# A change to a kernel

A Trainium2 kernel in raw Bass. Each change is traced through the code before it is run; then its result is given, and at the end why.

## The inputs

The reference program's inputs, by name, type and shape:

~~~text
x: float32 [6250, 256]
src: int32 [100000]
dst: int32 [100000]
edge_type_16: int32 [100000]
L0_gnn_relvectors: float32 [16, 256]
L0_gnn_w_ih: float32 [768, 256]
L0_gnn_w_hh: float32 [768, 256]
L0_gnn_b_ih: float32 [768]
L0_gnn_b_hh: float32 [768]
L0_ffn_sW1: float32 [256, 256]
L0_ffn_sb1: float32 [256]
L0_ffn_sW2: float32 [256, 128]
L0_ffn_sb2: float32 [128]
L0_ffn_sW3: float32 [128, 256]
L0_ffn_sb3: float32 [256]
L0_ffn_eW1: float32 [4, 256, 128]
L0_ffn_eb1: float32 [4, 128]
L0_ffn_eW2: float32 [4, 128, 64]
L0_ffn_eb2: float32 [4, 64]
L0_ffn_eW3: float32 [4, 64, 256]
L0_ffn_eb3: float32 [4, 256]
L0_ffn_gW: float32 [256, 4]
L0_ffn_gb: float32 [4]
L1_gnn_W: float32 [256, 256]
L1_gnn_b: float32 [256]
L1_ffn_Wr: float32 [256, 8]
L1_ffn_br: float32 [8]
L1_ffn_ln_g: float32 [8, 256]
L1_ffn_ln_b: float32 [8, 256]
L1_ffn_W1: float32 [8, 256, 1024]
L1_ffn_b1: float32 [8, 1024]
L1_ffn_W2: float32 [8, 1024, 256]
L1_ffn_b2: float32 [8, 256]
~~~

## The kernel

This version passes the check below. Parts that the changes do not touch are left out, as marked.

~~~python
from contextlib import ExitStack
import concourse.bass as bass
from concourse import mybir
F32 = mybir.dt.float32
BF16 = mybir.dt.bfloat16
I32 = mybir.dt.int32
ALU = mybir.AluOpType
ACT = mybir.ActivationFunctionType
AX = mybir.AxisListType.X
ds = bass.ds
P = 128
N = 6250
D = 256
C = D // P
NE = 100000
RELS = 16
NT = (N + P - 1) // P
NPAD = NT * P
GW = 4
GROUPS = NT // GW
W = GW * P
# ... lines 22 to 27 stand in the diff
EPS = 1e-5
H = 1024
HC = H // P
E0 = 4
E1 = 8
TT = 256
SUB = TT // P
CAP = NPAD + TT
RW = D + 1
CREDIT = 1
LOOP = "the loop's bounds and the edge windows keep it inside"
def program(nc, a, out):
    assert NT == GROUPS * GW + 1 and EP * EJ * P >= NE
    def narrow(value, low, high):
        return nc.s_assert_within(value, low, high, skip_runtime_bounds_check_because=LOOP)
    with ExitStack() as ctx:
        def sem(name):
            return ctx.enter_context(nc.semaphore(name))
        def sb(name, shape, dt, where=None):
            return (where or ctx).enter_context(nc.sbuf_tensor(name, shape, dt))
        bank = [ctx.enter_context(nc.psum_tensor(f"bank{i}", [P, 512], F32)) for i in range(8)]
        table1 = nc.dram_tensor("table1", (NPAD, PARTS * D), BF16).ap()
        table2 = nc.dram_tensor("table2", (NPAD, PARTS * D), BF16).ap()
# ... lines 51 to 57 left out
        zeros = sb("zeros", [P, W], F32)
        inv_deg = sb("inv_deg", [P, NT], F32)
        row_wt = sb("row_wt", [P, NT * 2], F32)
        place = sb("place", [P, NT * 2], I32)
        filler = sb("filler", [P, SUB, RW], F32)
        lists = sb("lists", [1, 3 * E1 + 1], I32)
        ts_idx = sb("ts_idx", [P, GW, E1], F32)
        def x_cols(first, count):
            return x_res[:, ds(first * D, count * D)]
        graph = ctx.enter_context(ExitStack())
        dstT = sb("dstT", [P, KCOLS], F32, graph)
# ... lines 69 to 82 stand in the diff
        stdev = sb("stdev", [P, GW], F32, graph)
        rstd = sb("rstd", [P, GW], F32, graph)
        part = sb("part", [P, GW, PARTS * D], BF16, graph)
        rest = sb("rest", [P, 2, 2, D], F32, graph)
        ln_mean = sb("ln_mean", [P, NT], F32, graph)
        ln_rstd = sb("ln_rstd", [P, NT], F32, graph)
        t0 = sb("t0", [P, C, W], F32, graph)
# ... lines 90 to 95 left out
        def settled(eng):
            eng.sem_inc(waits_passed, 1)
        class Chain:
            def __init__(self, eng, name, per):
                self.eng, self.sem, self.per = eng, sem(name), per
            def begin(self, round_):
                base = round_ * self.per
                self.base, self.n = base if isinstance(base, int) else self.eng.snap(base), 0
            def link(self, instruction):
                self.n += 1
                instruction.then_inc(self.sem, 1)
                self.eng.wait_ge(self.sem, self.base + self.n)
            def end(self):
                assert self.n <= self.per, self.n
                if self.n < self.per:
                    self.eng.sem_inc(self.sem, self.per - self.n)
        def ln_stats(dve, chain, var_ready, std_ready, g, w):
            settled(dve)
# ... lines 114 to 116 left out
            settled(dve)
# ... lines 118 to 133 left out
        layer0 = graph.enter_context(ExitStack())
# ... lines 135 to 140 left out
        relvec = wt("relvec", [RELS, D])
# ... lines 142 to 194 left out
        with nc.Block() as block:
            @block.sync
            def _(sp):
# ... lines 198 to 210 left out
                sp.sem_inc(s_left, CREDIT)
                def store(g, w):
                    sp.wait_ge(s_lo, CREDIT + 2 * g + (2 if w > 1 else 1))
                    sp.dma_start(table1[ds(g * W, w * P), :].rearrange("(t p) d -> p t d", p=P),
                                 part[:, 0:w, :]).then_inc(s_out, 16)
                    sp.wait_ge(s_out, 16 * g + 16)
                    sp.sem_inc(s_left, 1)
# ... lines 218 to 221 left out
            def _(pool):
                nc.gpsimd.iota(iw[0][:, :], pattern=[[1, P]], base=0, channel_multiplier=0).then_inc(iotas, 1)
                nc.gpsimd.iota(iw[1][:, :], pattern=[[P, NT]], base=0, channel_multiplier=0).then_inc(iotas, 1)
                nc.gpsimd.iota(iw[2][:, :], pattern=[[P, NT], [0, EJ]], base=0, channel_multiplier=0).then_inc(iotas, 1)
                nc.gpsimd.iota(iw[3][:, :], pattern=[[1, EJ]], base=0, channel_multiplier=EJ).then_inc(iotas, 1)
                nc.gpsimd.iota(iw[4][:, :], pattern=[[0, GW], [1, E1]], base=0, channel_multiplier=0).then_inc(iotas, 1)
# ... lines 228 to 234 left out
                nc.gpsimd.memset(zeros[:, :], 0.0).then_inc(consts_ready, 1)
                nc.gpsimd.memset(eps[:, :], EPS).then_inc(consts_ready, 1)
                pool.wait_ge(consts_ready, 4)
                nc.gpsimd.affine_select(out=ident[:, :], in_=ident[:, :], compare_op=ALU.not_equal, fill=1.0,
                                        base=0, pattern=[[-1, P]], channel_multiplier=1).then_inc(consts_ready, 1)
                nc.gpsimd.affine_select(out=ustrict[:, :], in_=ones[:, :], compare_op=ALU.is_gt, fill=0.0,
                                        base=0, pattern=[[1, P]], channel_multiplier=-1).then_inc(consts_ready, 1)
            @block.scalar
            def _(act):
                n = 0
                def load(dst, src):
                    nonlocal n
                    n += 1
                    act.dma_start(dst, src, allow_slow_non_contiguous=True).then_inc(loads_done, 16)
# ... lines 249 to 273 left out
                def group(g, w):
                    ln_sqrt(act, s_var, s_std, g, w)
                    for half in range((w + 1) // 2):
# ... lines 277 to 279 left out
                        act.wait_ge(s_left, g + CREDIT)
                        nc.scalar.activation(part[:, lo:lo + k, 0:D], h4[:, lo:lo + k, :],
                                             ACT.Copy).then_inc(s_hi, 1)
                    for half in range((w + 1) // 2):
# ... lines 284 to 286 left out
                        nc.scalar.activation(part[:, lo:lo + k, D:2 * D], rest[:, half, 0:k, :],
                                             ACT.Copy).then_inc(s_mid, 1)
                    for half in range((w + 1) // 2):
# ... lines 290 to 292 left out
                        nc.scalar.activation(part[:, lo:lo + k, 2 * D:3 * D], rest[:, half, 0:k, :],
                                             ACT.Copy).then_inc(s_lo, 1)
                act.wait_ge(consts_ready, 4)
                act.sem_inc(s_mid, CREDIT)
                act.sem_inc(s_lo, CREDIT)
                with act.Fori(0, GROUPS) as g:
                    group(g, GW)
                group(GROUPS, 1)
                act.wait_ge(loads_done, 16 * n)
            @block.vector
            def _(dve):
# ... lines 304 to 309 left out
                nc.vector.memset(dstT[:, CHUNKS:KCOLS], -1.0)
                nc.vector.memset(typeT[:, CHUNKS:KCOLS], 0.0)
                nc.vector.memset(srcT[:, CHUNKS:KCOLS], 0)
                dve.wait_ge(iotas, 5)
                nc.vector.tensor_copy(iota_row[:, :], iw[0][:, :])
# ... lines 315 to 318 left out
                chain.link(nc.vector.tensor_scalar(kidx[:, :], iw[3][:, :], 1.0, None, ALU.add))
# ... lines 320 to 327 left out
                chain.link(nc.vector.tensor_tensor(pad, pad, edge_f[0][0:EP, :], ALU.add))
                chain.link(nc.vector.tensor_reduce(bmm[0:EP, 1, :], pad.rearrange("p (j e) -> p j e", e=P), AX, ALU.min))
                top = bmm[0:EP, 0, :].unsqueeze(1).to_broadcast([EP, NT, EJ])
                low = bmm[0:EP, 1, :].unsqueeze(1).to_broadcast([EP, NT, EJ])
                nc.vector.tensor_tensor(ov[0:EP], top, wlow[0:EP], ALU.is_ge)
                chain.link(nc.vector.scalar_tensor_tensor(ov2[0:EP], wlow[0:EP], float(P), low, ALU.add, ALU.is_gt))
                chain.link(nc.vector.tensor_tensor(ov[0:EP], ov[0:EP], ov2[0:EP], ALU.mult))
                kb = kmb[0:EP, :].unsqueeze(1).to_broadcast([EP, NT, EJ])
                kp = kidx[0:EP, :].unsqueeze(1).to_broadcast([EP, NT, EJ])
# ... lines 337 to 340 left out
                for n in range(3):
                    dst = (dstT, srcT, typeT)[n]
                    view = dst[:, 0:CHUNKS].rearrange("p (k j) -> p j k", j=EJ)
# ... lines 344 to 353 left out
                chain.link(nc.vector.tensor_scalar(col[0:NT, 3:4], col[0:NT, 0:1], BIG, None, ALU.add))
                chain.link(nc.vector.tensor_scalar(col[0:NT, 4:5], col[0:NT, 2:3], 1.0, None, ALU.subtract))
                chain.link(nc.vector.tensor_tensor(col[0:NT, 5:6], col[0:NT, 3:4], col[0:NT, 4:5], ALU.min))
                chain.link(nc.vector.tensor_tensor(col[0:NT, 6:7], col[0:NT, 2:3], col[0:NT, 5:6], ALU.subtract))
                chain.link(nc.vector.tensor_scalar(coli[0:NT, 0:1], col[0:NT, 6:7], float(U - 1), None, ALU.add))
                chain.link(nc.vector.tensor_single_scalar(coli[0:NT, 1:2], coli[0:NT, 0:1], U.bit_length() - 1,
# ... lines 360 to 366 stand in the diff
                        for j0 in range(0, blocks, 4):
                            k = min(4, blocks - j0)
                            turned += 1
                            dve.wait_ge(raw_turned, turned)
                            nc.vector.tensor_copy(dst[:, c, j0 * P:(j0 + k) * P],
                                                  bank[(turned - 1) % 6][:, 0:k * P]).then_inc(raw_copied, 1)
                dve.wait_ge(loads_done, 16 * weights["loads"])
                chain.link(nc.vector.tensor_tensor(brz[:, :], bih[:, 0:4], bhh[:, 0:4], ALU.add))
# ... lines 375 to 378 left out
                def group(g, w):
                    chain.begin(g)
                    ln_stats(dve, chain, s_var, s_std, g, w)
                    nc.vector.tensor_copy(ln_mean[:, ds(g * GW, w)], mean_var[:, 0:w, 0])
                    nc.vector.tensor_copy(ln_rstd[:, ds(g * GW, w)], rstd[:, 0:w])
                    dve.wait_ge(s_mid, CREDIT + 2 * g)
                    ln_apply(g, w).then_inc(s_h, 1)
                    dve.wait_ge(s_h, g + 1)
                    for half in range((w + 1) // 2):
                        k, lo = min(2, w - 2 * half), 2 * half
                        dve.wait_ge(s_hi, 2 * g + half + 1)
                        dve.wait_ge(s_lo, CREDIT + 2 * g)
                        nc.vector.tensor_tensor(rest[:, half, 0:k, :], h4[:, lo:lo + k, :],
                                                part[:, lo:lo + k, 0:D], ALU.subtract).then_inc(s_r1, 1)
                    for half in range((w + 1) // 2):
                        k, lo = min(2, w - 2 * half), 2 * half
                        dve.wait_ge(s_mid, CREDIT + 2 * g + half + 1)
                        nc.vector.tensor_tensor(rest[:, half, 0:k, :], rest[:, half, 0:k, :],
                                                part[:, lo:lo + k, D:2 * D], ALU.subtract).then_inc(s_r2, 1)
                    chain.end()
                with dve.Fori(0, GROUPS) as g:
                    group(g, GW)
                group(GROUPS, 1)
            @block.tensor
            def _(pe):
# ... lines 404 to 426 left out
                for n, blocks in enumerate((6, 6, 2)):
                    for c in range(C):
                        for j0 in range(0, blocks, 4):
                            k = min(4, blocks - j0)
                            if turned >= 6:
                                pe.wait_ge(raw_copied, turned - 5)
                            for j in range(k):
                                last = nc.tensor.transpose(bank[turned % 6][:, j * P:(j + 1) * P],
                                                           wraw[n][:, j0 + j, c * P:(c + 1) * P], ident[:, :])
                            last.then_inc(raw_turned, 1)
                            turned += 1
        setup.close()
# ... lines 439 to 446 stand in the diff
        def window_values(eng, t):
            first = eng.value_load(windows[0:1, ds(t, 1)], min_val=0, max_val=CHUNKS - 1)
# ... lines 449 to 495 stand in the diff
            if not (isinstance(g, int) and g == 0 and i < 2):
                pe.wait_ge(q.evacuated, g * GW + i - 1)
            pe_window(pe, q, g * GW + i, bank[6 + i % 2])
        def router_buffers(name, where):
            f = {k: sb(f"{name}_{k}", [P, GW, E1], F32, where) for k in ("lg", "ex", "p", "c", "eq1", "eq2", "p2")}
            f.update({k: sb(f"{name}_{k}", [P, GW], F32, where) for k in ("m", "m1", "m2", "i", "s", "w1", "w2", "e")})
            return f
        def router_logits(f, chain, logits, w, experts):
# ... lines 504 to 506 left out
            m = f["m"][:, 0:w].unsqueeze(2).to_broadcast([P, w, experts])
            return nc.vector.tensor_tensor(lg, lg, m, ALU.subtract)
        def router_choice(f, chain, w, experts):
            def wide(v):
                return v[:, 0:w].unsqueeze(2).to_broadcast([P, w, experts])
            ex, p, c, eq1, eq2, p2 = (f[k][:, 0:w, 0:experts] for k in ("ex", "p", "c", "eq1", "eq2", "p2"))
            index = ts_idx[:, 0:w, 0:experts]
            chain.link(nc.vector.tensor_reduce(f["s"][:, 0:w], ex, AX, ALU.add))
            chain.link(nc.vector.reciprocal(f["s"][:, 0:w], f["s"][:, 0:w]))
            chain.link(nc.vector.tensor_tensor(p, ex, wide(f["s"]), ALU.mult))
            for source, m, eq in ((p, f["m1"], eq1), (p2, f["m2"], eq2)):
                chain.link(nc.vector.tensor_reduce(m[:, 0:w], source, AX, ALU.max))
                chain.link(nc.vector.tensor_tensor(c, source, wide(m), ALU.not_equal))
                chain.link(nc.vector.scalar_tensor_tensor(c, c, 16.0, index, ALU.mult, ALU.add))
                chain.link(nc.vector.tensor_reduce(f["i"][:, 0:w], c, AX, ALU.min))
                chain.link(nc.vector.tensor_tensor(eq, index, wide(f["i"]), ALU.is_equal))
                if eq is eq1:
                    chain.link(nc.vector.scalar_tensor_tensor(p2, eq1, -4.0, p, ALU.mult, ALU.add))
        hT = t0
        red4 = sb("red4", [P, GW, D + RELS], F32, layer0)
        ctT = sb("ctT", [RELS, W], F32, layer0)
        redT = sb("redT", [P, C, W], F32, layer0)
        rT = sb("rT", [P, C, W], F32, layer0)
        zT = sb("zT", [P, C, W], F32, layer0)
        tT = sb("tT", [P, C, W], F32, layer0)
        nT = sb("nT", [P, C, W], F32, layer0)
        a1T = sb("a1T", [P, 6, W], F32, layer0)
        a2T = sb("a2T", [P, 3, W], F32, layer0)
        gate5 = sb("gate5", [P, GW, E1], F32, layer0)
        gT = sb("gT", [E0 + 1, W], F32, layer0)
        deg = sb("deg", [P, GW], F32, layer0)
        f0 = router_buffers("f0", layer0)
        q1 = Gather("g1", table1, True)
# ... lines 540 to 546 stand in the diff
        L2_BANKS = (3, 4, 0)
        def halves(w):
            return [(half, 2 * half, min(2, w - 2 * half)) for half in range((w + 1) // 2)]
        def pe_d1(pe, g, w):
            n = w * P
            pe.wait_ge(S["h4_ready"], g + 1)
            pe.wait_ge(S["hi_done"], CREDIT + 2 * g)
            pe.wait_ge(S["r1_done"], CREDIT + 2 * g)
# ... lines 555 to 558 left out
            pe.wait_ge(q1.evacuated, g * GW + w)
            for i in range(w):
                last = nc.tensor.transpose(bank[2][0:RELS, i * P:(i + 1) * P], red4[:, i, D:D + RELS], ident[:, :])
# ... lines 562 to 638 left out
        def pe_d4(pe, g, w):
# ... lines 640 to 657 left out
            turn(g, w, 1, 5, "h2_ready", "h2T_ps", pe)
            pe.wait_ge(S["h2T_sb"], g + 1)
            for half, lo, k in halves(w):
# ... lines 661 to 666 left out
                last.then_inc(S["xt_ps"], 1)
        def act_d1(act, g, w):
# ... lines 669 to 674 left out
            nc.scalar.activation(ctT[:, 0:n], bank[2][0:RELS, 0:n], ACT.Copy).then_inc(S["ct_sb"], 1)
# ... lines 676 to 706 left out
            nc.scalar.activation(f0["ex"][:, 0:w, 0:E0], f0["lg"][:, 0:w, 0:E0], ACT.Exp).then_inc(S["ex_ready"], 1)
            act.wait_ge(S["mm_ready"], g + 1)
            nc.scalar.activation(f0["e"][:, 0:w], f0["m"][:, 0:w], ACT.Exp).then_inc(S["em_ready"], 1)
        def act_d4(act, g, w):
            n = w * P
            act.wait_ge(S["gT_ps"], g + 1)
# ... lines 713 to 719 stand in the diff
                                     bank[3 + half][:, 0:k * D].rearrange("p (t d) -> p t d", d=D),
                                     ACT.Copy).then_inc(S["hi_done"], 1)
            for half, lo, k in halves(w):
                act.wait_ge(S["r1_done"], CREDIT + 2 * g + half + 1)
                nc.scalar.activation(part[:, lo:lo + k, D:2 * D], rest[:, half, 0:k, :],
                                     ACT.Copy).then_inc(S["mid_done"], 1)
            for half, lo, k in halves(w):
# ... lines 727 to 732 stand in the diff
            dve.wait_ge(S["h2T_ps"], CREDIT + g)
            for i in range(w):
                t = g * GW + i
                last = nc.vector.tensor_scalar(h4[:, i, :], x_cols(t, 1), ln_mean[:, ds(t, 1)], ln_rstd[:, ds(t, 1)],
                                               ALU.subtract, ALU.mult)
            last.then_inc(S["h4_ready"], 1)
            dve.wait_ge(q1.evacuated, g * GW + w)
            chain.link(nc.vector.tensor_reduce(deg[:, 0:w], red4[:, 0:w, D:D + RELS], AX, ALU.add))
            chain.link(nc.vector.tensor_scalar(deg[:, 0:w], deg[:, 0:w], 1.0, None, ALU.add))
            nc.vector.reciprocal(inv_deg[:, ds(g * GW, w)], deg[:, 0:w])
# ... lines 743 to 746 left out
            for c in range(C):
# ... lines 748 to 750 left out
                nc.vector.scalar_tensor_tensor(tT[:, c, 0:n], bank[b_hn][:, 0:n], bhh[:, 4 + c:5 + c], rT[:, c, 0:n],
                                               ALU.add, ALU.mult).then_inc(S["t1_done"], 1)
                dve.wait_ge(S["t1_done"], 2 * g + c + 1)
                dve.wait_ge(S["in_ps"], 2 * g + c + 1)
                nc.vector.tensor_tensor(tT[:, c, 0:n], tT[:, c, 0:n], bank[b_in][:, 0:n],
                                        ALU.add).then_inc(S["t2_done"], 1)
            for c in range(C):
# ... lines 758 to 760 left out
                nc.vector.tensor_tensor(nT[:, c, 0:n], nT[:, c, 0:n], tT[:, c, 0:n], ALU.add).then_inc(S["hnew"], 1)
        def dve_d2(dve, chain, g, w):
            dve.wait_ge(S["back_ps"], g + 1)
            for half, lo, k in halves(w):
                xs = x_cols(g * GW + lo, k)
                last = nc.vector.tensor_tensor(xs, xs, bank[3 + half][:, 0:k * D], ALU.add)
# ... lines 767 to 769 left out
        def dve_d3(dve, chain, g, w):
# ... lines 771 to 777 left out
            chain.link(nc.vector.tensor_scalar(w1, e, 1.0, None, ALU.add))
# ... lines 779 to 781 left out
            wide = [v.unsqueeze(2).to_broadcast([P, w, E0]) for v in (w1, w2)]
# ... lines 783 to 785 left out
            chain.link(nc.vector.tensor_tensor(gate5[:, 0:w, 0:E0], eq1, eq2, ALU.add))
            dve.sem_inc(S["gates_ready"], 1)
        def dve_d4(dve, chain, g, w):
            for i in range(w):
# ... lines 790 to 792 left out
                chain.link(nc.vector.tensor_tensor(xs, xs, b_s[:, 0:D], ALU.add))
                for e in range(E0):
                    b = (b_02, b_13)[e % 2][:, (e // 2) * D:(e // 2 + 1) * D]
                    last = nc.vector.scalar_tensor_tensor(xs, b, gate5[:, i, e:e + 1], xs, ALU.mult, ALU.add)
# ... lines 797 to 799 left out
                if w < GW:
                    dve.sem_inc(S["comb_done"], GW - w)
            dve.wait_ge(S["comb_done"], GW * g + GW)
            ln_stats(dve, chain, S["x2_var"], S["x2_std"], g, w)
            ln_apply(g, w).then_inc(S["h2_ready"], 1)
            for half, lo, k in halves(w):
                dve.wait_ge(S["hi_done"], CREDIT + 2 * g + half + 1)
                dve.wait_ge(S["lo_done"], CREDIT + 2 * g)
                nc.vector.tensor_tensor(rest[:, half, 0:k, :], bank[3 + half][:, 0:k * D].rearrange("p (t d) -> p t d", d=D),
                                        part[:, lo:lo + k, 0:D], ALU.subtract).then_inc(S["r1_done"], 1)
            for half, lo, k in halves(w):
                dve.wait_ge(S["mid_done"], 2 * g + half + 1)
                nc.vector.tensor_tensor(rest[:, half, 0:k, :], rest[:, half, 0:k, :],
                                        part[:, lo:lo + k, D:2 * D], ALU.subtract).then_inc(S["r2_done"], 1)
            chain.end()
        def evacuate1(dve, g, i):
# ... lines 816 to 818 left out
            dve.wait_ge(q1.done, t + 1)
            nc.vector.tensor_copy(red4[:, i, :], bank[6 + i % 2][:, 0:D + RELS]).then_inc(q1.evacuated, 1)
        def run_graph(eng, gather, steps):
            for i in range(GW):
                gather(0, i)
            with eng.Fori(1, GROUPS) as g:
                for i in range(GW):
                    steps[i](g - 1, GW)
                    gather(g, i)
            for i in range(GW):
                steps[i](GROUPS - 1, GW)
                if i == 0:
                    gather(GROUPS, 0)
            for i in range(GW):
                steps[i](GROUPS, 1)
# ... lines 834 to 844 stand in the diff
            @block.scalar
# ... lines 846 to 853 stand in the diff
                dve.sem_inc(S["r1_done"], CREDIT)
                def gather(g, i):
                    dve_window(dve, q1, g * GW + i)
                    evacuate1(dve, g, i)
                run_graph(dve, gather,
# ... lines 859 to 874 stand in the diff
        total = sb("total", [P, GW, E1], F32, graph)
        region = sb("region", [P, E1], F32, graph)
        count = sb("count", [P, E1], F32, graph)
        pos_f = sb("pos_f", [P, GW, 2], F32, graph)
        pos = sb("pos", [P, 2 * GW], I32, graph)
# ... lines 880 to 886 stand in the diff
            pe.wait_ge(R["xn_ready"], g + 1)
            for c in range(C):
                for i in range(w):
                    last = nc.tensor.transpose(bank[c][:, i * P:(i + 1) * P], xr[:, i, 0, c * P:(c + 1) * P],
                                               ident[:, :])
            last.then_inc(R["xnT_ps"], 1)
            pe.wait_ge(R["xnT_sb"], g + 1)
# ... lines 894 to 900 left out
            last.then_inc(R["logit_ps"], 1)
        def pe_e2(pe, g, w):
            flat = chosen[:, 0:w, :].rearrange("p t e -> p (t e)")
            pe.wait_ge(R["chosen_ready"], g + 1)
            nc.tensor.matmul(bank[3][:, 0:w * E1], ustrict[:, :], flat, start=True, stop=True)
            nc.tensor.matmul(bank[4][:, 0:w * E1], ones[:, :], flat, start=True, stop=True).then_inc(R["rank_ps"], 1)
        def act_e1(act, g, w):
            n = w * P
            ln_sqrt(act, R["var"], R["std"], g, w)
            act.wait_ge(R["xnT_ps"], g + 1)
            for c in range(C):
                last = nc.scalar.activation(t0[:, c, 0:n], bank[c][:, 0:n], ACT.Copy)
            last.then_inc(R["xnT_sb"], 1)
            act.wait_ge(R["lg_ready"], g + 1)
            nc.scalar.activation(f1["ex"][:, 0:w, :], f1["lg"][:, 0:w, :], ACT.Exp).then_inc(R["ex_ready"], 1)
        def dve_e1(dve, chain, g, w):
# ... lines 917 to 923 stand in the diff
                    nc.vector.tensor_scalar(xr[:, i, s_, 0:D], x_cols(t, 1), mean_var[:, i, 0:1], rstd[:, i:i + 1],
                                            ALU.subtract, ALU.mult)
            last = nc.vector.tensor_copy(xr[:, 0:w, :, D:RW].bitcast(I32),
                                         place[:, ds(g * GW * 2, w * 2)].rearrange("p (t s a) -> p t s a", s=2, a=1))
            last.then_inc(R["xn_ready"], 1)
            dve.wait_ge(R["logit_ps"], g + 1)
            router_logits(f1, chain, bank[2][:, 0:w * E1], w, E1).then_inc(R["lg_ready"], 1)
        def dve_e2(dve, chain, g, w):
            dve.wait_ge(R["ex_ready"], g + 1)
            router_choice(f1, chain, w, E1)
            m1, m2, s = (f1[k][:, 0:w] for k in ("m1", "m2", "s"))
            chain.link(nc.vector.tensor_tensor(s, m1, m2, ALU.add))
            chain.link(nc.vector.reciprocal(s, s))
            wts = row_wt[:, ds(g * GW * 2, w * 2)].rearrange("p (t s) -> p t s", s=2)
# ... lines 938 to 940 left out
            nc.vector.tensor_tensor(chosen[:, 0:w, :], eq[0], eq[1], ALU.add).then_inc(R["chosen_ready"], 1)
            dve.wait_ge(R["rank_ps"], g + 1)
            nc.vector.tensor_copy(rank[:, 0:w, :], bank[3][:, 0:w * E1].rearrange("p (t e) -> p t e", e=E1))
            chain.link(nc.vector.tensor_copy(total[:, 0:w, :], bank[4][:, 0:w * E1].rearrange("p (t e) -> p t e", e=E1)))
            for i in range(w):
                nc.vector.tensor_tensor(rank[:, i, :], rank[:, i, :], count[:, :], ALU.add)
                chain.link(nc.vector.tensor_tensor(count[:, :], count[:, :], total[:, i, :], ALU.add))
            for s_ in range(2):
                chain.link(nc.vector.tensor_tensor(eq[s_], eq[s_], rank[:, 0:w, :], ALU.mult))
                chain.link(nc.vector.tensor_reduce(pos_f[:, 0:w, s_], eq[s_], AX, ALU.add))
            flat = pos_f[:, 0:w, :].rearrange("p t s -> p (t s)")
            nc.vector.tensor_copy(pos[:, 0:2 * w], flat).then_inc(R["pos_ready"], 1)
            chain.end()
        def evacuate2(dve, g, i):
            t = g * GW + i
            dve.wait_ge(q2.done, t + 1)
            xs = x_cols(t, 1)
            nc.vector.scalar_tensor_tensor(xs, bank[6 + i % 2][:, 0:D], inv_deg[:, ds(t, 1)], xs,
                                           ALU.mult, ALU.add).then_inc(q2.evacuated, 1)
        def scatter(pool, g, w):
            pool.wait_ge(R["pos_ready"], g + 1)
            settled(pool)
            for i in range(w):
                for s_ in range(2):
                    nc.gpsimd.indirect_dma_start(
                        out=routed, out_offset=bass.IndirectOffsetOnAxis(pos[:, 2 * i + s_:2 * i + s_ + 1], axis=0),
                        in_=xr[:, i, s_, :], in_offset=None).then_inc(R["scattered"], 16)
        ROWS_SCATTERED = 16 * 2 * GW
        def nothing(g, w):
            return None
# ... lines 971 to 988 stand in the diff
            def _(act):
                run_graph(act, lambda g, i: None, [lambda g, w: act_e1(act, g, w), nothing, nothing, nothing])
            @block.vector
            def _(dve):
                start = Chain(dve, "count_chain", 32)
                start.begin(0)
                start.link(nc.vector.tensor_scalar(region[:, :], ts_idx[:, 0, :], float(CAP), None, ALU.mult))
                start.link(nc.vector.tensor_copy(count[:, :], region[:, :]))
                chain = Chain(dve, "layer1_chain", 64)
                def gather(g, i):
                    dve_window(dve, q2, g * GW + i)
                    evacuate2(dve, g, i)
                run_graph(dve, gather, [lambda g, w: dve_e1(dve, chain, g, w), lambda g, w: dve_e2(dve, chain, g, w),
                                        nothing, nothing])
                rows_i, tiles_i = lists[0:1, 0:E1], lists[0:1, E1:2 * E1]
                start.link(nc.vector.tensor_tensor(rows_i, count[0:1, :], region[0:1, :], ALU.subtract))
                start.link(nc.vector.tensor_scalar(tiles_i, rows_i, float(TT - 1), float(TT), ALU.add, ALU.max))
                start.link(nc.vector.tensor_single_scalar(tiles_i, tiles_i, TT.bit_length() - 1, ALU.arith_shift_right))
                start.link(nc.vector.memset(lists[0:1, 2 * E1:2 * E1 + 1], 0))
                for e in range(E1):
                    start.link(nc.vector.tensor_tensor(lists[0:1, 2 * E1 + e + 1:2 * E1 + e + 2],
                                                       lists[0:1, 2 * E1 + e:2 * E1 + e + 1],
                                                       lists[0:1, E1 + e:E1 + e + 1], ALU.add))
        graph.close()
# ... lines 1013 to 1019 left out
        to = sb("to", [P, SUB], I32, ffn)
# ... lines 1021 to 1024 left out
        names = "tail_done to_ready xs_loaded xs_turned xeT_ready g1_ps gelu_done y_ps y_ready y_out expert_done".split()
        X = {n: sem("x_" + n) for n in names}
        WLOADS = 6
        def expert_tiles(eng, body, before_expert=None):
            with eng.Fori(0, E1 // 2) as pair:
                for b in range(2):
# ... lines 1031 to 1033 left out
                    tiles = eng.value_load(lists[0:1, ds(e + E1, 1)], min_val=1, max_val=NPAD // TT + 1)
                    first = eng.value_load(lists[0:1, ds(e + 2 * E1, 1)], min_val=0, max_val=E1 * (NPAD // TT + 1))
                    with eng.Fori(0, tiles) as j:
                        body(b, e, j, eng.snap(first + j))
        with nc.Block() as block:
            @block.sync
            def _(sp):
                with sp.Fori(0, E1) as e:
                    rows_ = sp.value_load(lists[0:1, ds(e, 1)], min_val=0, max_val=NPAD)
                    at = narrow(rows_ + e * CAP, 0, E1 * CAP - TT)
                    sp.dma_start(routed[ds(at, TT), :].rearrange("(p s) d -> p s d", p=P),
                                 filler[:, :, :]).then_inc(X["tail_done"], 16)
                sp.wait_ge(X["tail_done"], 16 * E1)
                def load(b, e, j, n):
                    sp.wait_ge(X["xs_turned"], n + CREDIT)
                    sp.wait_ge(X["to_ready"], n + CREDIT)
                    at = narrow(e * CAP + j * TT, 0, E1 * CAP - TT)
                    sp.dma_start(xs[:, :, :],
                                 routed[ds(at, TT), :].rearrange("(p s) d -> p s d", p=P)).then_inc(X["xs_loaded"], 16)
                expert_tiles(sp, load)
            @block.gpsimd
            def _(pool):
                def load_expert(b, e):
                    loads = ((W1[b][:, :, :], a["L1_ffn_W1"][ds(e, 1), :, :].rearrange("a (c p) h -> p (a c) h", p=P)),
                             (W2[b][:, :, :], a["L1_ffn_W2"][ds(e, 1), :, :].rearrange("a (c p) h -> p (a c) h", p=P)),
                             (b1[b][:, :], a["L1_ffn_b1"][ds(e, 1), :].rearrange("a (c p) -> p (a c)", p=P)),
                             (b2[b][:, :], a["L1_ffn_b2"][ds(e, 1), :]),
# ... lines 1061 to 1063 left out
                    for dst, src in loads:
                        pool.dma_start(dst, src, allow_slow_non_contiguous=True).then_inc(w_loaded[b], 16)
# ... lines 1066 to 1070 left out
                def next_expert(b, e):
                    pool.wait_ge(X["expert_done"], e + CREDIT)
# ... lines 1073 to 1079 left out
                def store(b, e, j, n):
                    for s in range(SUB):
                        pool.wait_ge(X["y_ready"], CREDIT + SUB * n + s + 1)
                        settled(pool)
                        nc.gpsimd.indirect_dma_start(
                            out=results, out_offset=bass.IndirectOffsetOnAxis(to[:, s:s + 1], axis=0),
                            in_=ys[:, s, :], in_offset=None).then_inc(X["y_out"], 16)
# ... lines 1087 to 1090 left out
            def _(pe):
                def weights_here(b, e):
                    pe.wait_ge(w_loaded[b], (e - b) * (8 * WLOADS) + 16 * WLOADS)
                def tile(b, e, j, n):
                    pe.wait_ge(X["xs_loaded"], n * 16 + 16)
                    pe.wait_ge(X["xeT_ready"], n + CREDIT)
# ... lines 1097 to 1102 left out
                    pe.wait_ge(X["xeT_ready"], CREDIT + n + 1)
# ... lines 1104 to 1112 left out
                    for s in range(SUB):
                        pe.wait_ge(X["y_ready"], n * SUB + s + CREDIT)
# ... lines 1115 to 1121 left out
                pe.sem_inc(X["xs_turned"], CREDIT)
                pe.sem_inc(X["expert_done"], CREDIT)
                with pe.Fori(0, E1 // 2) as pair:
                    for b in range(2):
# ... lines 1126 to 1128 left out
                        first = pe.value_load(lists[0:1, ds(e + 2 * E1, 1)], min_val=0, max_val=E1 * (NPAD // TT + 1))
# ... lines 1130 to 1134 left out
            def _(act):
                act.sem_inc(X["gelu_done"], HC)
# ... lines 1137 to 1145 left out
            def _(dve):
                def tile(b, e, j, n):
                    dve.wait_ge(X["xs_turned"], CREDIT + n + 1)
# ... lines 1149 to 1154 left out
                    nc.vector.tensor_copy(to[:, :], xs[:, :, D].bitcast(I32)).then_inc(X["to_ready"], 1)
# ... lines 1156 to 1158 left out
                for name in ("xeT_ready", "to_ready", "y_ready"):
                    dve.sem_inc(X[name], CREDIT)
# ... lines 1161 to 1165 left out
        c_half, c_used, c_out = (sem("c_" + n) for n in ("half", "used", "out"))
# ... lines 1167 to 1172 left out
        with nc.Block() as block:
            @block.scalar
            def _(act):
# ... lines 1176 to 1182 left out
            def _(dve):
                dve.sem_inc(c_used, 2 * GW)
# ... lines 1185 to 1200 left out
            def _(sp):
# ... lines 1202 to 1206 left out
                sp.dma_start(out[GROUPS * W:N, :], x_res[0:N - GROUPS * W, (NT - 1) * D:NT * D]).then_inc(c_out, 16)
                sp.wait_ge(c_out, 16 * (GROUPS + 1))
# ... lines 1209 to 1228 left out
~~~

## The check

Each version is built for the chip and then run in the instruction-level simulator with its race detector on. The run must end, and the outputs must be finite and agree with the reference within bounds. A version can fail by a data race, a semaphore race, a deadlock, NaN or inf, wrong values, a read of memory that it has not written, or a refusal by the build. The simulator fills memory that was never written with NaN and refuses most reads of bytes that still belong to an earlier tile. The race detector takes semaphore waits and drains, with what follows from them, as order. Queue order serves between TensorE's matmuls and transposes, except in the row-tile case below; on another engine it does not order a compute instruction's write after an earlier compute instruction's read, whatever the distance. It also counts as data races, when nothing orders them, two engines on one PSUM bank and 32-partition quadrant, reads included; two matmuls from different row tiles of one tiling mode into one bank and quadrant; and two Pool instructions in which different Q7 cores both read or both write the same 16 partitions, the cores being counted from each operand's start partition. A wait on an engine's compute instruction covers its earlier compute instructions. Most reads of SBUF or PSUM bytes last written under another tensor's name are refused, padding included.

## Change 1, to the kernel above

~~~diff
--- before.py
+++ after.py
@@ -22,6 +22,7 @@
 EP, EJ = 112, 7
 CHUNKS = EP * EJ
 U = 4
+M = 4
 KCOLS = CHUNKS + U
 PARTS = 3
 BIG = float(1 << 20)
@@ -69,14 +70,16 @@
         typeT = sb("typeT", [P, KCOLS], F32, graph)
         srcT = sb("srcT", [P, KCOLS], I32, graph)
         windows = sb("windows", [1, 3 * NT], I32, graph)
+        rounds = sb("rounds", [1, NT + 1], I32, graph)
         tbase = sb("tbase", [P, NT], F32, graph)
         iota_row = sb("iota_row", [P, P], BF16, graph)
         zlhs = zeros[:, 0:P // 2].bitcast(BF16)
         zrhs = zeros[:, 0:136].bitcast(BF16)
-        rows = [sb(f"rows{s}", [P, PARTS * D], BF16, graph) for s in range(U)]
-        onehot = sb("onehot", [P, U, P], BF16, graph)
-        typehot = sb("typehot", [P, U, RELS], BF16, graph)
-        idx = sb("idx", [P, U], I32, graph)
+        rows = sb("rows", [P, M * U, PARTS * D], BF16, graph)
+        onehot = sb("onehot", [P, M * U, P], BF16, graph)
+        typehot = sb("typehot", [P, M * U, RELS], BF16, graph)
+        idx = sb("idx", [P, M * U], I32, graph)
+        spare = sb("spare", [P, 4], F32, graph)
         h4 = sb("h4", [P, GW, D], F32, graph)
         stats = sb("stats", [P, GW, 6], F32, graph)
         mean_var = sb("mean_var", [P, GW, 2], F32, graph)
@@ -360,7 +363,13 @@
                                                           ALU.arith_shift_right))
                 nc.vector.tensor_copy(col[0:NT, 7:8], coli[0:NT, 1:2]).then_inc(col_ready, 1)
                 dve.wait_ge(row_ready, 1)
-                nc.vector.tensor_copy(windows[0:1, :], bank[7][0:1, 0:3 * NT])
+                chain.link(nc.vector.tensor_copy(windows[0:1, :], bank[7][0:1, 0:3 * NT]))
+                chain.link(nc.vector.tensor_scalar(rounds[:, 0:NT], windows[:, 2 * NT:3 * NT], float(M - 1), None,
+                                                   ALU.add))
+                chain.link(nc.vector.tensor_tensor(rounds[:, NT:NT + 1], rounds[:, NT - 1:NT],
+                                                   windows[:, 2 * NT - 1:2 * NT], ALU.add))
+                chain.link(nc.vector.tensor_single_scalar(rounds[:, :], rounds[:, :], M.bit_length() - 1,
+                                                          ALU.arith_shift_right))
                 turned = 0
                 for n, (dst, blocks) in enumerate(((wihT, 6), (whhT, 6), (gcnT, 2))):
                     for c in range(C):
@@ -439,8 +448,10 @@
         class Gather:
             def __init__(self, name, table, with_types):
                 self.table, self.with_types = table, with_types
+                self.idx_landed = sem(name + "_idx_landed")
+                self.landed = [sem(f"{name}_rows_landed{m}") for m in range(M)]
+                self.rows_ready = sem(name + "_rows_ready")
                 self.used = sem(name + "_rows_used")
-                self.landed = [sem(f"{name}_rows_landed{s}") for s in range(U)]
                 self.hot = sem(name + "_onehot_ready")
                 self.done = sem(name + "_window_done")
                 self.evacuated = sem(name + "_window_evacuated")
@@ -449,47 +460,81 @@
             blocks = eng.value_load(windows[0:1, ds(t + NT, 1)], min_val=1, max_val=CHUNKS // U)
             before = eng.value_load(windows[0:1, ds(t + 2 * NT, 1)], min_val=0, max_val=NT * CHUNKS // U)
             return first, blocks, before
-        def pool_window(pool, q, t):
-            _, blocks, before = window_values(pool, t)
-            with pool.Fori(0, blocks) as j:
-                n = pool.snap((before + j) * U)
-                for s in range(U):
-                    pool.wait_ge(q.hot, n + s + 1)
+        def ring(eng, n):
+            return narrow(eng.snap((n % M) * U), 0, (M - 1) * U)
+        def sp_indices(sp, q):
+            with sp.Fori(0, NT) as t:
+                first, blocks, before = window_values(sp, t)
+                with sp.Fori(0, blocks) as j:
+                    n = sp.snap(before + j)
+                    k = narrow(sp.snap(first + j * U), 0, CHUNKS - 1)
+                    slot = ring(sp, n)
+                    sp.wait_ge(q.rows_ready, n + 1)
+                    sp.dma_start(idx[:, ds(slot, U)], srcT[:, ds(k, U)],
+                                 allow_slow_non_contiguous=True).then_inc(q.idx_landed, 16)
+                    sp.wait_ge(q.idx_landed, n * 16 + 16)
+                    settled(sp)
+        def pool_begin(pool, q, column):
+            pool.sem_inc(q.rows_ready, M - 1)
+            pool.dma_start(spare[:, column:column + 1], zeros[:, 0:1],
+                           allow_slow_non_contiguous=True).then_inc(q.landed[M - 1], 16)
+        def pool_rounds(pool, q, r0, r1):
+            with pool.Fori(r0, r1) as r:
+                for m in range(M):
+                    n = pool.snap(r * M + m)
+                    pool.wait_ge(q.idx_landed, n * 16 + 16)
+                    pool.wait_ge(q.used, n + 1)
                     settled(pool)
-                    nc.gpsimd.indirect_dma_start(
-                        out=rows[s][:, :], out_offset=None, in_=q.table,
-                        in_offset=bass.IndirectOffsetOnAxis(idx[:, s:s + 1], axis=0)).then_inc(q.landed[s], 16)
+                    for s in range(m * U, (m + 1) * U):
+                        nc.gpsimd.indirect_dma_start(
+                            out=rows[:, s, :], out_offset=None, in_=q.table,
+                            in_offset=bass.IndirectOffsetOnAxis(idx[:, s:s + 1], axis=0)).then_inc(q.landed[m], 16)
+                    if m == 0:
+                        pool.wait_ge(q.landed[M - 1], r * (16 * U) + 16)
+                    else:
+                        pool.wait_ge(q.landed[m - 1], r * (16 * U) + 16 * U)
+                    pool.sem_inc(q.rows_ready, 1)
+        def pool_end(pool, q, r):
+            pool.wait_ge(q.landed[M - 1], r * (16 * U) + 16)
+            pool.sem_inc(q.rows_ready, 1)
+        def rounds_value(eng, t, low):
+            return eng.value_load(rounds[0:1, ds(t, 1)], min_val=low, max_val=NT * CHUNKS // (U * M) + 1)
         def dve_window(dve, q, t):
             first, blocks, before = window_values(dve, t)
             base = tbase[:, ds(t, 1)]
             with dve.Fori(0, blocks) as j:
-                n = dve.snap((before + j) * U)
-                for s in range(U):
-                    k = narrow(first + j * U + s, 0, KCOLS - 1)
-                    dve.wait_ge(q.used, n + s + 1)
-                    nc.vector.tensor_copy(idx[:, s:s + 1], srcT[:, ds(k, 1)])
-                    last = nc.vector.tensor_scalar(onehot[:, s, :], iota_row[:, :], base, dstT[:, ds(k, 1)],
-                                                   ALU.add, ALU.is_equal)
-                    if q.with_types:
-                        last = nc.vector.tensor_scalar(typehot[:, s, :], iota_row[:, 0:RELS], typeT[:, ds(k, 1)],
-                                                       None, ALU.is_equal)
-                    last.then_inc(q.hot, 1)
+                n = dve.snap(before + j)
+                k = narrow(dve.snap(first + j * U), 0, CHUNKS - 1)
+                slot = ring(dve, n)
+                dve.wait_ge(q.used, n + 1)
+                last = nc.vector.scalar_tensor_tensor(
+                    onehot[:, ds(slot, U), :], iota_row[:, :].unsqueeze(1).to_broadcast([P, U, P]), base,
+                    dstT[:, ds(k, U)].unsqueeze(2).to_broadcast([P, U, P]), ALU.add, ALU.is_equal)
+                if q.with_types:
+                    last = nc.vector.tensor_tensor(
+                        typehot[:, ds(slot, U), :], iota_row[:, 0:RELS].unsqueeze(1).to_broadcast([P, U, RELS]),
+                        typeT[:, ds(k, U)].unsqueeze(2).to_broadcast([P, U, RELS]), ALU.is_equal)
+                last.then_inc(q.hot, 1)
         def pe_window(pe, q, t, acc):
             first, blocks, before = window_values(pe, t)
             width = D + RELS if q.with_types else D
             nc.tensor.matmul(acc[:, 0:width], zlhs, zrhs[:, 0:width], start=True, stop=False, skip_group_check=True)
             with pe.Fori(0, blocks) as j:
                 n = pe.snap(before + j)
+                slot = ring(pe, n)
+                pe.wait_ge(q.hot, n + 1)
+                pe.wait_ge(q.rows_ready, n + M + 1)
                 for s in range(U):
-                    pe.wait_ge(q.landed[s], n * 16 + 16)
-                    pe.wait_ge(q.hot, n * U + s + 1)
+                    hot = onehot[:, ds(narrow(slot + s, 0, M * U - 1), 1), :].rearrange("p a e -> p (a e)")
+                    at = ds(narrow(slot + s, 0, M * U - 1), 1)
                     for part_ in range(PARTS):
-                        last = nc.tensor.matmul(acc[:, 0:D], onehot[:, s, :], rows[s][:, part_ * D:(part_ + 1) * D],
+                        last = nc.tensor.matmul(acc[:, 0:D], hot,
+                                                rows[:, at, part_ * D:(part_ + 1) * D].rearrange("p a d -> p (a d)"),
                                                 start=False, stop=False, skip_group_check=True)
                     if q.with_types:
-                        last = nc.tensor.matmul(acc[:, D:width], onehot[:, s, :], typehot[:, s, :],
+                        last = nc.tensor.matmul(acc[:, D:width], hot, typehot[:, at, :].rearrange("p a d -> p (a d)"),
                                                 start=False, stop=False, skip_group_check=True)
-                    last.then_inc(q.used, 1)
+                last.then_inc(q.used, 1)
             nc.tensor.matmul(acc[:, 0:width], zlhs, zrhs[:, 0:width], start=False, stop=True,
                              skip_group_check=True).then_inc(q.done, 1)
         def pe_windows(pe, q, g, i):
@@ -540,7 +585,7 @@
         names = ("h4_ready hT_ps ct_ps ct_sb redT_ps hT_sb redT_sb r_ps z_ps in_ps hn_ps r_act z_act t1_done t2_done "
                  "n_act hnew back_ps x1_var x1_std h1_ready h1T_ps h1T_sb gate_ps l1_ps l1_act l2_ps l2_act "
                  "lg_ready ex_ready mm_ready em_ready gates_ready gT_ps gT_sb l3_ps comb_done x2_var x2_std "
-                 "h2_ready h2T_ps h2T_sb xt_ps hi_done r1_done mid_done r2_done lo_done table2_out table2_left").split()
+                 "h2_ready h2T_ps h2T_sb xt_ps hi_done r1_done mid_done r2_done lo_done table2_out").split()
         S = {n: sem("d_" + n) for n in names}
         L3_BANKS = ((1, 5, 2), (3, 4, 0))
         L1_BANKS = (5, 3, 4, 0, 1, 5)
@@ -713,7 +758,7 @@
             nc.scalar.activation(gT[:, 0:n], bank[2][0:E0 + 1, 0:n], ACT.Copy).then_inc(S["gT_sb"], 1)
             ln_sqrt(act, S["x2_var"], S["x2_std"], g, w)
             act_turned(act, g, w, 1, 5, "h2T_ps", "h2T_sb", CREDIT)
-            act.wait_ge(S["table2_left"], g + CREDIT)
+            act.wait_ge(S["table2_out"], 16 * g + 16)
             for half, lo, k in halves(w):
                 act.wait_ge(S["xt_ps"], 2 * g + half + 1)
                 nc.scalar.activation(part[:, lo:lo + k, 0:D],
@@ -727,6 +772,9 @@
                 act.wait_ge(S["r2_done"], 2 * g + half + 1)
                 nc.scalar.activation(part[:, lo:lo + k, 2 * D:3 * D], rest[:, half, 0:k, :],
                                      ACT.Copy).then_inc(S["lo_done"], 1)
+            act.wait_ge(S["lo_done"], CREDIT + 2 * g + len(halves(w)))
+            act.dma_start(table2[ds(g * W, w * P), :].rearrange("(t p) d -> p t d", p=P),
+                          part[:, 0:w, :]).then_inc(S["table2_out"], 16)
         def dve_d1(dve, chain, g, w):
             n = w * P
             chain.begin(g)
@@ -834,11 +882,13 @@
         with nc.Block() as block:
             @block.gpsimd
             def _(pool):
-                with pool.Fori(0, NT) as t:
-                    pool_window(pool, q1, t)
+                pool_begin(pool, q1, 0)
+                total_rounds = rounds_value(pool, NT, 1)
+                pool_rounds(pool, q1, 0, total_rounds)
+                pool_end(pool, q1, total_rounds)
             @block.tensor
             def _(pe):
-                pe.sem_inc(q1.used, U)
+                pe.sem_inc(q1.used, M)
                 pe.sem_inc(S["h2T_ps"], CREDIT)
                 run_graph(pe, lambda g, i: pe_windows(pe, q1, g, i),
                           [lambda g, w, f=f: f(pe, g, w) for f in (pe_d1, pe_d2, pe_d3, pe_d4)])
@@ -846,8 +896,10 @@
             def _(act):
                 act.sem_inc(S["hi_done"], CREDIT)
                 act.sem_inc(S["lo_done"], CREDIT)
+                act.dma_start(spare[:, 1:2], zeros[:, 0:1], allow_slow_non_contiguous=True).then_inc(S["table2_out"], 16)
                 run_graph(act, lambda g, i: None,
                           [lambda g, w, f=f: f(act, g, w) for f in (act_d1, act_d2, act_d3, act_d4)])
+                act.wait_ge(S["table2_out"], 16 * (GROUPS + 2))
             @block.vector
             def _(dve):
                 chain = Chain(dve, "layer0_chain", 64)
@@ -859,16 +911,7 @@
                           [lambda g, w, f=f: f(dve, chain, g, w) for f in (dve_d1, dve_d2, dve_d3, dve_d4)])
             @block.sync
             def _(sp):
-                def store(g, w):
-                    sp.wait_ge(S["lo_done"], CREDIT + 2 * g + (2 if w > 1 else 1))
-                    sp.dma_start(table2[ds(g * W, w * P), :].rearrange("(t p) d -> p t d", p=P),
-                                 part[:, 0:w, :]).then_inc(S["table2_out"], 16)
-                    sp.wait_ge(S["table2_out"], 16 * g + 16)
-                    sp.sem_inc(S["table2_left"], 1)
-                sp.sem_inc(S["table2_left"], CREDIT)
-                with sp.Fori(0, GROUPS) as g:
-                    store(g, GW)
-                store(GROUPS, 1)
+                sp_indices(sp, q1)
         f1 = router_buffers("f1", graph)
         chosen = sb("chosen", [P, GW, E1], F32, graph)
         rank = sb("rank", [P, GW, E1], F32, graph)
@@ -880,7 +923,7 @@
         xr = sb("xr", [P, GW, 2, RW], F32, graph)
         q2 = Gather("g2", table2, False)
         names = ("var std xn_ready xnT_ps xnT_sb logit_ps lg_ready ex_ready chosen_ready rank_ps pos_ready "
-                 "scattered rows_left").split()
+                 "scattered").split()
         R = {n: sem("r_" + n) for n in names}
         def pe_e1(pe, g, w):
             n = w * P
@@ -917,7 +960,7 @@
             chain.begin(g)
             dve.wait_ge(q2.evacuated, g * GW + w)
             ln_stats(dve, chain, R["var"], R["std"], g, w)
-            dve.wait_ge(R["rows_left"], g + CREDIT)
+            dve.wait_ge(R["scattered"], ROWS_SCATTERED * g + 16)
             for i in range(w):
                 t = g * GW + i
                 for s_ in range(2):
@@ -971,18 +1014,26 @@
         with nc.Block() as block:
             @block.gpsimd
             def _(pool):
-                steps = [nothing, nothing, nothing, lambda g, w: scatter(pool, g, w)]
-                run_graph(pool, lambda g, i: pool_window(pool, q2, g * GW + i), steps)
+                pool.dma_start(spare[:, 3:4], zeros[:, 0:1], allow_slow_non_contiguous=True).then_inc(R["scattered"], 16)
+                pool_begin(pool, q2, 2)
+                pool_rounds(pool, q2, 0, rounds_value(pool, GW, 1))
+                with pool.Fori(1, GROUPS) as g:
+                    pool_rounds(pool, q2, rounds_value(pool, g * GW, 1), rounds_value(pool, g * GW + GW, 2))
+                    scatter(pool, g - 1, GW)
+                done_rounds = rounds_value(pool, NT - 1, 1)
+                total_rounds = rounds_value(pool, NT, 1)
+                with pool.If(total_rounds > done_rounds):
+                    pool_rounds(pool, q2, done_rounds, total_rounds)
+                pool_end(pool, q2, total_rounds)
+                scatter(pool, GROUPS - 1, GW)
+                scatter(pool, GROUPS, 1)
+                pool.wait_ge(R["scattered"], ROWS_SCATTERED * GROUPS + 16 * 3)
             @block.sync
             def _(sp):
-                sp.sem_inc(R["rows_left"], CREDIT)
-                with sp.Fori(0, GROUPS) as g:
-                    sp.wait_ge(R["scattered"], ROWS_SCATTERED * (g + 1))
-                    sp.sem_inc(R["rows_left"], 1)
-                sp.wait_ge(R["scattered"], ROWS_SCATTERED * GROUPS + 16 * 2)
+                sp_indices(sp, q2)
             @block.tensor
             def _(pe):
-                pe.sem_inc(q2.used, U)
+                pe.sem_inc(q2.used, M)
                 steps = [lambda g, w: pe_e1(pe, g, w), lambda g, w: pe_e2(pe, g, w), nothing, nothing]
                 run_graph(pe, lambda g, i: pe_windows(pe, q2, g, i), steps)
             @block.scalar
~~~

### Trace

1. The hunks, in order.
   - Constants: `M = 4`.
   - SBUF: adds `rounds` [1, 50] and `spare`. `rows`, `onehot`, `typehot` and `idx` become rings of 16 slots.
   - DVE setup: `windows` is now linked, and three instructions fill `rounds`.
   - `Gather`: `idx_landed`, four `landed`, `rows_ready`. New `ring`, `sp_indices`, `pool_begin`, `pool_rounds`, `pool_end`. `dve_window` and `pe_window` now signal once per block of U = 4 chunks.
   - `table2` store: moves from SP to ACT; `table2_left` goes.
   - Layer 0 block: Pool runs rounds, SP runs `sp_indices`, `used` starts at 4.
   - Layer 1: `rows_left` goes, DVE waits on `scattered` directly, and Pool mixes rounds with scatters.

2. Who writes `rounds`? `windows` holds first, blocks and before, 49 columns each. `rounds[t] = before[t] + 3`. Column 49 is `rounds[48] + windows[97]`, which is before[48] + 3 + blocks[48] = total + 3. The shift by 2 then gives ceil(before/4), and ceil(total/4) in column 49. Every step goes through `chain.link`, so each read follows a completed write. The setup block ends before Pool loads the values. No byte is read unwritten.

3. Can SP overwrite an `idx` slot while a gather reads it? `rows_ready` starts at 3. Pool step n issues gather n, waits for gather n-1 (step 0 for the dummy DMA's 16), and increments, giving n + 4. SP for block n waits for n + 1, which is Pool step n-3, so gather n-4 has landed. Blocks 0, 1 and 2 start on the initial 3. Block 4 reuses slot 0 at value 5, after step 1, when gather 0 has landed. The slot is free.

4. Do partial counts fool the `landed` waits? Each `landed[m]` takes four DMAs of 16 per round. In round r, m = 1 waits for r*64 + 64 on `landed[0]`, which is everything issued there so far. m = 0 waits for r*64 + 16 on `landed[3]`, dummy included, which is again everything. The Trainium skill's DMA page says only the full increment means the data landed, and these waits always ask for the full amount. `idx_landed` is likewise waited for by SP after each DMA. This is ordered.

5. Rows and one-hots. Pool step n waits `used >= n + 1`, with 4 as the start, so PE has finished block n-4. DVE uses the same wait before it overwrites `onehot` and `typehot`. PE for block n waits `hot >= n + 1` and `rows_ready >= n + 5`, which is Pool step n + 1, so gather n has landed. Slot reads are therefore covered. The consequence to follow is that PE's block n needs Pool to complete step n + 1 or `pool_end`.

6. What happens at the end of the list? Pool runs `with pool.Fori(r0, r1) as r:` with four steps per round, so n reaches 4*ceil(total/4) - 1. Each step opens with `pool.wait_ge(q.idx_landed, n * 16 + 16)`. The only increments of `idx_landed` are in `sp_indices`, whose loops are `sp.Fori(0, NT)` and `sp.Fori(0, blocks)`. Its final value is exactly 16*total.
   - Take total = 237: rounds = 60, and steps run to n = 239.
   - Step 236 waits for 3792 = 16*237, which is met. Step 237 waits for 3808, and SP has no block 237 to issue.
   - Pool stops there for ever. `rows_ready` stays at 236 + 4 = 240. PE's last block, 236, needs 241, so PE stops too, then DVE on `q1.done`.
   - Take total = 236: rounds = 59, the last step is 235, and `pool_end` waits for `landed[3] >= 59*64 + 16` and gives `rows_ready` 240. PE's block 235 needs 240. It completes.
   So the design finishes only when total is a multiple of 4.

7. Is total forced to a multiple of 4? Blocks per window come from `(count + U - 1) >> 2`, window by window, and nothing printed rounds the sum over 49 windows. If the edges are ordered by destination and spread evenly over the nodes, a full window holds about 2050 edges, near 16 chunks plus overlap, so 4 or 5 blocks each. The last window, 106 nodes, would then take about 4. All fives would give 48*5 + 4 = 244, a multiple of 4, but some windows fit into 16 chunks and take 4, so the sum moves off that value. The edge list itself is not printed, so the residue cannot be fixed exactly; three residues of four hang. The If for `total_rounds > done_rounds` shows a partial last round is expected, yet no padded index load goes with it.

8. The ACT store. The dummy DMA gives `table2_out` 16. Group g waits 16*g + 16, so all earlier stores are done before `part` is rewritten. The store itself follows `lo_done` at CREDIT + 2g + halves, ACT's own last increment, which covers the earlier `hi` and `mid` writes. The final wait is 16*(48 + 2) = 800: one dummy, 48 groups and the tail. This closes.

9. Layer 1's scatters. DVE for g waits ROWS_SCATTERED*g + 16, the dummy included. `scatter(g - 1)` comes after the rounds of group g. Those rounds need `used` only up to blocks of group g, and PE reaches those after steps on g-1. `dve_e1` of g-1 wants scatters up to g-2, issued one iteration earlier, so no cycle arises. The final wait is 256*48 + 48: 48 groups, two tail scatters and one dummy. This closes.

10. Operands. The widened `scalar_tensor_tensor` has two SBUF tensors and `base`, all starting at partition 0. Broadcasts use step 0 in later dims, and the bf16 output lies in SBUF. Plain DMAs go through SP, ACT and Pool without casts. `rows` grows by 12*1536 = 18432 bytes per partition and the hot arrays by about 3.5 KiB; the total cannot be formed from the printed lines.

11. Forecast. Ring, landing counts and the two moved waits hold. The weak point is step 6: Pool rounds up to whole rounds of four, and SP signals only real blocks. With total not divisible by 4, Pool waits on `idx_landed` for ever in layer 0, on every schedule. Only a lucky total escapes. A deadlock is forecast.

Verdict before the run: it deadlocks (chance of passing: 24 in 100).

### Result

The version deadlocked.

~~~text
DeadlockException: Deadlock detected!
simulate(): machine quiescent with 20 timeline(s) still parked — deadlock:
  core 0 I-2990: parked on SemWait { wait: SyncWait { sync_type: semaphore, id: 158, ant_name: Some("d_x1_var"), wait_mode: sem_ge_imm, wait_value: Some(12), wait_reg: None }, receive_overhead_ns: 8 }
  core 0 I-4205: parked on SemWait { wait: SyncWait { sync_type: semaphore, id: 138, ant_name: Some("g1_window_done"), wait_mode: sem_ge_imm, wait_value: Some(49), wait_reg: None }, receive_overhead_ns: 7 }
[cut]
~~~

## Trying a fix

Step 6 found it. I-4205's `g1_window_done` >= 49 is `evacuate1` at t = 48, the last window; I-2990's `d_x1_var` >= 12 is likely ACT awaiting group 11 behind it. The printout is cut. A repair must supply `idx_landed` beyond the real blocks, with valid indices.

~~~diff
--- before.py
+++ after.py
@@ -475,4 +475,14 @@
                     sp.wait_ge(q.idx_landed, n * 16 + 16)
                     settled(sp)
+            _, blocks, before = window_values(sp, NT - 1)
+            end = sp.snap(before + blocks)
+            with sp.Fori(0, M - 1) as j:
+                n = sp.snap(end + j)
+                slot = ring(sp, n)
+                sp.wait_ge(q.rows_ready, n + 1)
+                sp.dma_start(idx[:, ds(slot, U)], srcT[:, CHUNKS:KCOLS],
+                             allow_slow_non_contiguous=True).then_inc(q.idx_landed, 16)
+                sp.wait_ge(q.idx_landed, n * 16 + 16)
+                settled(sp)
         def pool_begin(pool, q, column):
             pool.sem_inc(q.rows_ready, M - 1)
~~~

Three padded loads bring `idx_landed` to 16*(total + 3), enough for any last round; their zero indices name row 0. SP's last wait is total + 3 on `rows_ready`, whose final value is at least total + 4, and Pool's last `used` wait is at most total + 3. Both layers use the function. The remaining risk is a fault in layer 1 that the deadlock hid, or a refusal of the added register arithmetic. Chance of passing: 82 in 100.

The patched version passed the check.

The run confirms that total was not a multiple of 4 and that the added loads close the deadlock; the patched version was not run on a chip. The patch cures the fault and keeps the rounds of M. It costs three extra index loads per layer, none of which a gather uses when total divides by 4. Ending Pool's last round at total would also do if `pool_end` then waited for the last real gather on that gather's own `landed` semaphore; its present wait on `landed[M - 1]` would not be met after a partial round. So "A repair must supply `idx_landed` beyond the real blocks" was too strict. Naming ACT for I-2990 rests on the left-out `ln_sqrt`.

## Why change 1 failed

The rule comes from the code's own counts: a consumer's last wait may not exceed what its producer signals. Before the change `pool_window` ran `pool.Fori(0, blocks)` and `dve_window` signalled `q.hot` over the same blocks, so the counts agreed for every total. On a chip (not run) the same wait could never be met; the Trainium skill's page on debugging hangs lists unsatisfiable semaphore waits as a cause.

The trace in hindsight. The forecast was right. Step 6 decided it, and its 237 and 236 examples recount correctly. Step 8 is false in "16*(48 + 2) = 800" and "48 groups": NT // GW is 49 // 4 = 12, so the wait is 16*(12 + 2) = 224. Step 9 is false in "256*48 + 48: 48 groups": ROWS_SCATTERED is 16*2*4 = 128, so the wait is 128*12 + 48 = 1584. Neither slip touches the finding. Step 7 also reads too much into the If: `total_rounds > done_rounds` only skips the last rounds when earlier rounds already cover the last window, which can also happen when total divides by 4 (before 237, total 240), so it does not show that a partial last round is expected. Step 7 rested on a guess about edge order and left the residue open; the deadlock and the patched version's pass imply that this input's total is not a multiple of 4.

To carry over. When a consumer loop is regrouped into rounds with the count rounded up, compare its last waits with the producer's final semaphore value for totals that do not divide evenly.
